# A change to a kernel

A Trainium2 kernel in Tile for eight cores. Each change is traced through the code before it is run; then its result is given, and at the end why.

## The inputs

From the reference program:

~~~python
kernel_name = 'mk_adj_resnorm_d1_adj_r2_4fe635'
_drawn_inputs = setup_float32
def setup_float32(seed: int=0):
    np.random.seed(seed)
    _w = jnp.asarray
    def _rec_inputs():
        import jax
        import jax.numpy as jnp
        _gk = jax.random.key(0)
        x = 7.22e-05 + 1 * jax.random.normal(jax.random.fold_in(_gk, 1), (32, 256, 256), jnp.float32)
        _a = jax.random.bernoulli(jax.random.fold_in(_gk, 2), 0.0625, (32, 256, 256))
        _a = jnp.logical_or(_a, jnp.swapaxes(_a, -1, -2))
        _a = jnp.logical_or(_a, jnp.eye(256, dtype=bool))
        _af = _a.astype(jnp.float32)
        _af = _af * jax.random.uniform(jax.random.fold_in(_gk, 3), (32, 256, 256), jnp.float32, 0.05, 1)
        adj = _af
        return (x, adj)
    x, adj = _rec_inputs()
    def _L0_gnn_setup():
        import jax, jax.numpy as jnp
        import numpy as np
        EMBED_DIM = 256
        NUM_HEADS = 8
        HEAD_DIM = EMBED_DIM // NUM_HEADS
        SCALE = HEAD_DIM ** (-0.5)
        B, S = (16, 512)
        key = jax.random.key(0)
        ks = jax.random.split(key, 12)
        init = lambda k, shape: jax.random.normal(k, shape, dtype=jnp.float32) * EMBED_DIM ** (-0.5)
        return {'x': jax.random.normal(ks[0], (B, S, EMBED_DIM), dtype=jnp.float32), 'adj_matrix': jax.random.uniform(ks[1], (B, S, S), dtype=jnp.float32), 'bond_matrix': jax.random.uniform(ks[2], (B, S, S), dtype=jnp.float32), 'Wq': init(ks[3], (EMBED_DIM, EMBED_DIM)), 'bq': jnp.zeros((EMBED_DIM,), jnp.float32), 'Wk': init(ks[4], (EMBED_DIM, EMBED_DIM)), 'bk': jnp.zeros((EMBED_DIM,), jnp.float32), 'Wv': init(ks[5], (EMBED_DIM, EMBED_DIM)), 'bv': jnp.zeros((EMBED_DIM,), jnp.float32), 'Wo': init(ks[6], (EMBED_DIM, EMBED_DIM)), 'bo': jnp.zeros((EMBED_DIM,), jnp.float32), 'seq_len': S}
    _L0_gnn_all = _L0_gnn_setup()
    _L0_gnn_in = {k: v for k, v in _L0_gnn_all.items() if k in ('Wq', 'bq', 'Wk', 'bk', 'Wv', 'bv', 'Wo', 'bo')}
    del _L0_gnn_all
    return {'x': x, 'adj': adj, 'L0_gnn_Wq': _L0_gnn_in['Wq'], 'L0_gnn_bq': _L0_gnn_in['bq'], 'L0_gnn_Wk': _L0_gnn_in['Wk'], 'L0_gnn_bk': _L0_gnn_in['bk'], 'L0_gnn_Wv': _L0_gnn_in['Wv'], 'L0_gnn_bv': _L0_gnn_in['bv'], 'L0_gnn_Wo': _L0_gnn_in['Wo'], 'L0_gnn_bo': _L0_gnn_in['bo']}
def setup_float32(seed=0):
    import zlib
    import numpy as np
    out = dict(_drawn_inputs(seed))
    spreads = {'L0_gnn_bq': (0.0, 0.457),
     'L0_gnn_bk': (0.0, 0.57),
     'L0_gnn_bv': (0.0, 0.1),
     'L0_gnn_bo': (0.0, 0.1)}
    factors = {}
    for name, (base, spread) in spreads.items():
        noise = np.random.default_rng([zlib.crc32(name.encode()), seed]).standard_normal(out[name].shape)
        drawn = base * np.exp(spread * noise) if base else spread * noise
        out[name] = jnp.asarray(drawn.astype(out[name].dtype))
    for name, factor in factors.items():
        out[name] = (out[name] * factor).astype(out[name].dtype)
    return out
def setup_inputs():
    return {k: jnp.asarray(v).astype(jnp.bfloat16) for k, v in setup_float32(0).items()}
~~~

## The kernel

This version passes the check below.

~~~python
from concourse import mybir
from concourse.masks import make_identity
from concourse.replica_groups import (
    CoreAddress,
    get_dma_mask_from_physical,
    logical_to_physical_core_id,
)
BF16 = mybir.dt.bfloat16
F32 = mybir.dt.float32
AF = mybir.ActivationFunctionType
ALU = mybir.AluOpType
AX = mybir.AxisListType
POOL = mybir.EngineType.Pool
SP = mybir.EngineType.SP
B, S, E, H, D = 4, 256, 256, 8, 32
EPS = 1e-5
SCALE2 = 2.0 * D ** -0.5
CORES = ("core_a", "core_b", "hbm")
def input_shard_spec():
    return {"x": (CORES, None, None), "adj": (CORES, None, None)}
def route_to_rank0(arm):
    rank = arm.logical % 8
    me = logical_to_physical_core_id(arm.logical, 0)
    dst = logical_to_physical_core_id(arm.logical - rank, 0)
    to = CoreAddress.from_physical(dst)
    return rank, to.pnc, to.rid, get_dma_mask_from_physical(me, dst)
def arrivals_at_rank0(arm):
    dst = logical_to_physical_core_id(arm.logical, 0)
    return sum(
        get_dma_mask_from_physical(logical_to_physical_core_id(arm.logical + r, 0), dst).bit_count()
        for r in range(1, 8)
    )
def kernel(tc, ins, outs):
    nc = tc.nc
    x, adj, out = ins["x"], ins["adj"], outs[0]
    L = B - 1
    with (
        tc.sbuf_pool(name="const", bufs=1) as const,
        tc.sbuf_pool(name="work", bufs=2) as work,
        tc.psum_pool(name="ps_s", bufs=2) as ps_s,
        tc.psum_pool(name="ps_m", bufs=3) as ps_m,
        tc.psum_pool(name="ps_c", bufs=1) as ps_c,
    ):
        xa = const.tile([128, B, 2, 2, E], BF16, name="xa")
        wn = {k: const.tile([128, 2, E], BF16, name=f"wn_{k}") for k in "qkvo"}
        wT = {k: const.tile([128, 2, E], BF16, name=f"wT_{k}") for k in "qkvo"}
        bias = const.tile([128, 4, 2], BF16, name="bias")
        bo2 = const.tile([128, E], BF16, name="bo2")
        ones = const.tile([128, 128], BF16, name="ones")
        half = const.tile([128, 2], F32, name="half")
        eps = const.tile([128, 1], F32, name="eps")
        ident = const.tile([128, 128], BF16, name="ident")
        cent = const.tile([128, 2, E], BF16, name="cent")
        warm = const.tile([128, 256], BF16, name="warm")
        xaT = [const.tile([128, 2, 2, S], BF16, name=f"xaT{b}") for b in range(B)]
        qT = [[const.tile([128, S], BF16, name=f"qT{b}{g}") for g in range(2)] for b in range(B)]
        kT = [[const.tile([128, S], BF16, name=f"kT{b}{g}") for g in range(2)] for b in range(B)]
        va = [const.tile([128, 2, H, D + 1], BF16, name=f"va{b}") for b in range(B)]
        rall = const.tile([128, B, 2, H], F32, name="rall")
        y = [const.tile([128, 2, E], BF16, name=f"y{b}") for b in range(L)]
        ylast = [const.tile([128, E], BF16, name=f"ylast{j}") for j in range(2)]
        land = const.tile([128, L, 7, 2, E], BF16, name="land")
        landlast = const.tile([128, 2, 7, E], BF16, name="landlast")
        def load(i, src, b0, b1):
            nc.sync.dma_start(
                out=xa[:, b0:b1, i], in_=src[b0:b1].rearrange("b (j p) e -> p b j e", p=128)
            )
        def load_w(k):
            nc.sync.dma_start(
                out=wn[k][:], in_=ins[f"L0_gnn_W{k}"][:, :].rearrange("(g p) e -> p g e", p=128)
            )
        nc.scalar.preload_act_table_set("natural_log_exp_and_others")
        nc.vector.memset(warm[:], 0.0)
        load(0, x, 0, 1)
        load_w("q")
        load_w("k")
        load(1, adj, 0, 1)
        load_w("v")
        load(0, x, 1, 2)
        load(1, adj, 1, 2)
        load_w("o")
        load(0, x, 2, 3)
        load(0, x, 3, 4)
        load(1, adj, 2, 3)
        load(1, adj, 3, 4)
        def load_bias(i):
            src = ins[f"L0_gnn_b{'qkvo'[i]}"]
            nc.gpsimd.dma_start(out=bias[:, i], in_=src[:].rearrange("(g p) -> p g", p=128))
        make_identity(nc, ident[:])
        load_bias(0)
        load_bias(1)
        load_bias(2)
        load_bias(3)
        nc.vector.memset(ones[:], 1.0)
        nc.vector.memset(bo2[:], 0.0)
        nc.gpsimd.memset(half[:], -0.5)
        nc.gpsimd.memset(eps[:], EPS)
        for b in range(B):
            nc.gpsimd.memset(va[b][:, :, :, D : D + 1], 1.0)
        nc.gpsimd.memset(cent[:], -1.0 / E)
        for g in range(2):
            nc.gpsimd.tensor_scalar(
                cent[:, g, g * 128 : (g + 1) * 128], ident[:], -1.0 / E, None, op0=ALU.add
            )
        def act_copy(o, i):
            nc.scalar.activation(o, i, AF.Copy)
        def dve_copy(o, i):
            nc.vector.tensor_copy(o, i)
        def transposes(p, src):
            for ec in range(2):
                for j in range(2):
                    nc.tensor.transpose(
                        p[:, ec, j * 128 : (j + 1) * 128], src[:, j, ec * 128 : (ec + 1) * 128], ident[:]
                    )
        def transpose4(dst, src, copy):
            p = ps_m.tile([128, 2, 256], BF16, name="pt4", tag="m")
            transposes(p, src)
            copy(dst, p[:])
        def transpose_xa(b, copy):
            p = ps_m.tile([128, 2, 2, 256], BF16, name="pt8", tag="m")
            for i in range(2):
                transposes(p[:, i], xa[:, b, i])
            copy(xaT[b][:], p[:])
        def proj_qk(which, b, gs, eng):
            i = "qk".index(which)
            dst = (qT, kT)[i][b]
            p = ps_m.tile([128, len(gs), S], F32, name="pq", tag="m")
            for n, g in enumerate(gs):
                for ec in range(2):
                    nc.tensor.matmul(
                        p[:, n], wT[which][:, ec, g * 128 : (g + 1) * 128], xaT[b][:, 0, ec],
                        start=ec == 0, stop=ec == 1,
                    )
            for n, g in enumerate(gs):
                bp = bias[:, i, g : g + 1]
                if eng == "act":
                    nc.scalar.activation(dst[g][:], p[:, n], AF.Identity, bias=bp)
                else:
                    nc.vector.tensor_scalar(dst[g][:], p[:, n], bp, None, op0=ALU.add)
        def proj_v(b, copy):
            p = ps_m.tile([128, 2, H, D], F32, name="pv", tag="m")
            for kc in range(2):
                for ec in range(2):
                    nc.tensor.matmul(
                        p[:, kc], xaT[b][:, 0, ec, kc * 128 : (kc + 1) * 128], wT["v"][:, ec],
                        start=ec == 0, stop=ec == 1,
                    )
            copy(va[b][:, :, :, 0:D], p[:])
        def prep_out(copy):
            p = ps_m.tile([128, 2, E], F32, name="pw", tag="m")
            for fc in range(2):
                for g in range(2):
                    nc.tensor.matmul(
                        p[:, fc], wn["o"][:, g, fc * 128 : (fc + 1) * 128], cent[:, g], start=g == 0, stop=g == 1
                    )
            copy(wT["o"][:], p[:])
        def prep_bias():
            p = ps_m.tile([1, E], F32, name="pb", tag="m")
            for g in range(2):
                nc.tensor.matmul(p[:], bias[:, 2, g : g + 1], wT["o"][:, g], start=g == 0, stop=False)
            for g in range(2):
                nc.tensor.matmul(p[:], bias[:, 3, g : g + 1], cent[:, g], start=False, stop=g == 1)
            dve_copy(bo2[0:1, :], p[:])
        def unit_mm(b, u):
            if b < L:
                s = ps_s.tile([128, 2, 2, S], F32, name="s", tag="s")
                for kc in range(2):
                    for hh in range(2):
                        g, r = divmod(2 * u + hh, 4)
                        rw = slice(32 * r, 32 * r + 32)
                        nc.tensor.matmul(
                            s[:, hh, kc], kT[b][g][rw, kc * 128 : (kc + 1) * 128], qT[b][g][rw, :],
                            start=True, stop=True,
                        )
            else:
                j, a = divmod(u, 2)
                s = ps_s.tile([128, 2, 2, 2, 128], F32, name="s2", tag="s")
                for g in range(2):
                    for kc in range(2):
                        for rr in range(2):
                            r = 2 * a + rr
                            rw = slice(32 * r, 32 * r + 32)
                            nc.tensor.matmul(
                                s[:, rr, g, kc], kT[b][g][rw, kc * 128 : (kc + 1) * 128],
                                qT[b][g][rw, j * 128 : (j + 1) * 128], start=True, stop=True,
                            )
            return s
        def unit_mult(b, u, s):
            if b < L:
                m = work.tile([128, 2, 2, S], BF16, name="m", tag="sm", bufs=3)
                nc.vector.tensor_tensor(
                    m[:], s[:], xaT[b][:, 1].unsqueeze(1).to_broadcast([128, 2, 2, S]), op=ALU.mult
                )
                return m
            j, a = divmod(u, 2)
            m = work.tile([128, 4, 2, 128], BF16, name="m2", tag="sm", bufs=3)
            n = 2 if u == 3 else 4
            for i in range(0, 4, n):
                nc.vector.tensor_tensor(
                    m[:, i : i + n], s[:].rearrange("p r g k q -> p (r g) k q")[:, i : i + n],
                    xaT[b][:, 1, :, j * 128 : (j + 1) * 128].unsqueeze(1).to_broadcast([128, n, 2, 128]),
                    op=ALU.mult,
                )
            return m
        def unit_exp(b, u, m, pT):
            if b < L:
                nc.scalar.activation(pT[:, 2 * u : 2 * u + 2], m[:], AF.Exp, scale=SCALE2)
                return
            j, a = divmod(u, 2)
            n = 2 if u == 3 else 4
            for i in range(0, 4, n):
                nc.scalar.activation(
                    pT[:, j, 4 * a + i : 4 * a + i + n], m[:, i : i + n], AF.Exp, scale=SCALE2
                )
        def pv_mm(b, j, pT, c, rows):
            for r in rows:
                for g in range(2):
                    h = 4 * g + r
                    for kc in range(2):
                        lhs = pT[:, h, kc, j * 128 : (j + 1) * 128] if b < L else pT[:, j, 2 * r + g, kc]
                        nc.tensor.matmul(c[:, h], lhs, va[b][:, kc, h], start=kc == 0, stop=kc == 1)
        def pv_norm(b, j, c, cn):
            r = rall[:, b, j].unsqueeze(2)
            nc.vector.reciprocal(r, c[:, :, D : D + 1])
            nc.vector.tensor_tensor(
                cn.rearrange("p (h d) -> p h d", d=D), c[:, :, 0:D], r.to_broadcast([128, H, D]), op=ALU.mult
            )
        def pv(b, j, pT, cn):
            c = ps_c.tile([128, H, D + 1], F32, name="c", tag="c")
            pv_mm(b, j, pT, c, range(4))
            pv_norm(b, j, c, cn)
        def ctx_T(js, cns, copy):
            n = 128 * len(js)
            pt = ps_m.tile([128, 2, n], BF16, name="pt", tag="m")
            for i in range(len(js)):
                for g in range(2):
                    nc.tensor.transpose(
                        pt[:, g, i * 128 : (i + 1) * 128], cns[i][:, g * 128 : (g + 1) * 128], ident[:]
                    )
            cT = work.tile([128, 2, n], BF16, name="cT", tag="cT")
            copy(cT[:], pt[:])
            return cT
        def out_res(b, js):
            o = ps_m.tile([128, len(js), E], F32, name="o", tag="m")
            for i, j in enumerate(js):
                for ec in range(2):
                    nc.tensor.matmul(
                        o[:, i], xaT[b][:, 0, ec, j * 128 : (j + 1) * 128], cent[:, ec],
                        start=i + ec == 0, stop=False,
                    )
                nc.tensor.matmul(o[:, i], ones[:], bo2[:], start=False, stop=False)
            return o
        def out_ctx(o, cT):
            for i in range(o.shape[1]):
                for g in range(2):
                    nc.tensor.matmul(
                        o[:, i], cT[:, g, i * 128 : (i + 1) * 128], wT["o"][:, g],
                        start=False, stop=g == 1 and i == o.shape[1] - 1,
                    )
        def norm_pool(b, o):
            oc = work.tile([128, 2, E], F32, name="oc", tag="oc")
            act_copy(oc[:], o[:])
            sq = work.tile([128, 2, E], F32, name="sq", tag="sq")
            ss = work.tile([128, 2], F32, name="ss", tag="ss")
            nc.gpsimd.tensor_tensor(sq[:], oc[:], oc[:], op=ALU.mult)
            w = E // 2
            while w:
                dst = sq[:, :, 0:w] if w > 1 else ss[:].unsqueeze(2)
                nc.gpsimd.tensor_tensor(dst, sq[:, :, 0:w], sq[:, :, w : 2 * w], op=ALU.add)
                w //= 2
            nc.gpsimd.tensor_scalar(ss[:], ss[:], 1.0 / E, EPS, op0=ALU.mult, op1=ALU.add)
            nc.gpsimd.tensor_tensor(ss[:], ss[:], half[:], op=ALU.pow)
            nc.gpsimd.tensor_tensor(
                y[b][:], oc[:], ss[:].unsqueeze(2).to_broadcast([128, 2, E]), op=ALU.mult
            )
        def stats_act(b, o):
            sq = work.tile([128, E], F32, name="sqa", tag="sqa")
            ss = work.tile([128, 2], F32, name="ssa", tag="ssa")
            for j in range(2):
                nc.scalar.activation(sq[:], o[:, j], AF.Square, accum_out=ss[:, j : j + 1])
            nc.gpsimd.tensor_scalar(ss[:], ss[:], 1.0 / E, EPS, op0=ALU.mult, op1=ALU.add)
            nc.gpsimd.tensor_tensor(ss[:], ss[:], half[:], op=ALU.pow)
            return ss
        def scale_act(b, o, ss):
            for j in range(2):
                nc.scalar.activation(y[b][:, j], o[:, j], AF.Copy, scale=ss[:, j : j + 1])
        def norm_dve(o, dst):
            st = work.tile([128, 6], F32, name="st", tag="st")
            mv = work.tile([128, 2], F32, name="mv", tag="mv")
            nc.vector.bn_stats(st[:], o)
            nc.vector.bn_aggr(mv[:], st[:])
            nc.scalar.activation(mv[:, 1:2], mv[:, 1:2], AF.Ln, bias=eps[:])
            nc.scalar.activation(mv[:, 1:2], mv[:, 1:2], AF.Exp, scale=-0.5)
            nc.vector.tensor_scalar(dst, o, mv[:, 0:1], mv[:, 1:2], op0=ALU.subtract, op1=ALU.mult)
        def norm_act(o, dst):
            sq = work.tile([128, E], F32, name="sql", tag="sqa")
            ss = work.tile([128, 1], F32, name="ssl", tag="ssl")
            nc.scalar.activation(sq[:], o, AF.Square, accum_out=ss[:])
            nc.scalar.activation(ss[:], ss[:], AF.Ln, scale=1.0 / E, bias=eps[:])
            nc.scalar.activation(ss[:], ss[:], AF.Exp, scale=-0.5)
            nc.scalar.activation(dst, o, AF.Copy, scale=ss[:])
        with tc.collective(
            replica_groups=[list(range(8))], shared_outs=[land[:], landlast[:]], sems=B + 1
        ) as cc:
            waited = []
            def ship(sem, src, mine, slot, landing, theirs):
                for arm in tc.SwitchCoreId([POOL, SP], n=128):
                    rank, pnc, rid, mask = route_to_rank0(arm)
                    if rank:
                        cc.remote_dma(
                            slot(rank - 1), src, remote_sem=cc.sems[sem],
                            pid=pnc, routing_id=rid, dma_engine_mask=mask,
                        )
                    else:
                        if not waited:
                            cc.wait_entry_barrier(synchronizes=[land[:], landlast[:]])
                        nc.sync.dma_start(out=mine, in_=src)
                        cc.wait_inc(cc.sems[sem], arrivals_at_rank0(arm), acquire=[landing])
                        for dst, part in theirs:
                            nc.sync.dma_start(out=dst, in_=part)
                waited.append(1)
            out_bj = out.rearrange("(r b) (j p) e -> b j p r e", b=B, p=128)
            def ship_batch(b):
                ship(
                    b, y[b][:], out[b].rearrange("(j p) e -> p j e", p=128),
                    lambda r: land[:, b, r], land[:, b],
                    [(out_bj[b, j][:, 1:8], land[:, b, :, j]) for j in range(2)],
                )
            def ship_last(j):
                ship(
                    L + j, ylast[j][:], out[L, j * 128 : (j + 1) * 128],
                    lambda r: landlast[:, j, r], landlast[:, j],
                    [(out_bj[L, j][:, 1:8], landlast[:, j])],
                )
            pTs, cns, hold = {}, {}, {}
            def attend_pv(p, j):
                if j == 0:
                    cns[p] = work.tile([128, 2, E], BF16, name="cn", tag="cn")
                pv(p, j, pTs[p], cns[p][:, j])
            def attend_T(p, copy):
                hold[p] = ctx_T((0, 1), [cns[p][:, 0], cns[p][:, 1]], copy)
            def attend_out(p):
                o = out_res(p, (0, 1))
                out_ctx(o, hold[p])
                norm_pool(p, o)
                ship_batch(p)
            def last_cn(j):
                cns[L, j] = work.tile([128, E], BF16, name="cnl", tag="cnl")
                return cns[L, j][:]
            def warmup(n):
                wp = ps_m.tile([128, 256], F32, name="wp", tag="m")
                for _ in range(n):
                    nc.tensor.matmul(wp[:], warm[:, 0:128], warm[:], start=True, stop=True)
            def side(b, u):
                if b == 0:
                    if u == 0:
                        proj_qk("q", 0, (1,), "act")
                        proj_qk("k", 0, (1,), "act")
                        transpose4(wT["v"][:], wn["v"], act_copy)
                    if u == 1:
                        transpose_xa(1, dve_copy)
                        proj_v(0, act_copy)
                    if u == 2:
                        proj_qk("q", 1, (0, 1), "act")
                        proj_qk("k", 1, (0, 1), "dve")
                    if u == 3:
                        prep_out(dve_copy)
                        proj_v(1, act_copy)
                    return
                p = b - 1
                if b < L:
                    if u == 0:
                        if p > 0:
                            attend_out(p - 1)
                        transpose_xa(b + 1, dve_copy)
                        if p == 0:
                            prep_bias()
                    if u == 1:
                        proj_qk("q", b + 1, (0, 1), "act")
                        attend_pv(p, 0)
                    if u == 2:
                        proj_qk("k", b + 1, (0, 1), "act")
                        attend_pv(p, 1)
                    if u == 3:
                        attend_T(p, dve_copy)
                        proj_v(b + 1, act_copy)
                else:
                    if u == 0:
                        attend_out(p - 1)
                        attend_pv(p, 0)
                    if u == 1:
                        attend_pv(p, 1)
                        attend_T(p, dve_copy)
                        hold["o"] = out_res(p, (0, 1))
                    if u == 2:
                        out_ctx(hold["o"], hold[p])
                        hold["ss"] = stats_act(p, hold["o"])
                        pv(L, 0, pTs[L], last_cn(0))
                    if u == 3:
                        hold["c"] = ps_c.tile([128, H, D + 1], F32, name="c", tag="c")
                        pv_mm(L, 1, pTs[L], hold["c"], (0, 1))
            with tc.manual_schedule(
                engines={mybir.EngineType.PE, mybir.EngineType.DVE, mybir.EngineType.Activation}
            ):
                warmup(10)
                transpose4(xaT[0][:, 0], xa[:, 0, 0], dve_copy)
                warmup(2)
                transpose4(wT["q"][:], wn["q"], act_copy)
                warmup(1)
                transpose4(wT["k"][:], wn["k"], dve_copy)
                warmup(1)
                transpose4(xaT[0][:, 1], xa[:, 0, 1], dve_copy)
                proj_qk("q", 0, (0,), "act")
                proj_qk("k", 0, (0,), "dve")
                units = [(b, u) for b in range(B) for u in range(4)]
                s_next = unit_mm(0, 0)
                for i, (b, u) in enumerate(units):
                    if u == 0:
                        if b < L:
                            pTs[b] = work.tile([128, H, 2, S], BF16, name="pT", tag="pT")
                        else:
                            pTs[b] = work.tile([128, 2, H, 2, 128], BF16, name="pT2", tag="pT")
                    m = unit_mult(b, u, s_next)
                    if i + 1 < len(units):
                        s_next = unit_mm(*units[i + 1])
                    side(b, u)
                    unit_exp(b, u, m, pTs[b])
                cT = ctx_T((0,), [cns[L, 0][:]], dve_copy)
                o = [out_res(L, (j,)) for j in range(2)]
                out_ctx(o[0], cT)
                norm_dve(o[0][:, 0], ylast[0][:])
                ship_last(0)
                pv_mm(L, 1, pTs[L], hold["c"], (2, 3))
                scale_act(L - 1, hold["o"], hold["ss"])
                ship_batch(L - 1)
                pv_norm(L, 1, hold["c"], last_cn(1))
                cT = ctx_T((1,), [cns[L, 1][:]], dve_copy)
                out_ctx(o[1], cT)
                norm_act(o[1][:, 0], ylast[1][:])
                ship_last(1)
~~~

## The check

Each version is built for the chip and then run in the instruction-level simulator with its race detector on. The run must end, and the outputs must be finite and agree with the reference within bounds. A version can fail by a data race, a semaphore race, a deadlock, NaN or inf, wrong values, a read of memory that it has not written, or a refusal by the build. The simulator fills memory that was never written with NaN and refuses most reads of bytes that still belong to an earlier tile. Tile gives a tile its slot at its first write; tiles of one tag take their slots in the order in which the code first writes them, while other ready work may be reordered; a deadlock over slots is found when the kernel is built.

## Change 1, to the kernel above

~~~diff
--- before.py
+++ after.py
@@ -121,6 +121,11 @@
             for i in range(2):
                 transposes(p[:, i], xa[:, b, i])
             copy(xaT[b][:], p[:])
+        def transpose_w(k, g, copy):
+            p = ps_m.tile([128, 2, 128], BF16, name="ptw", tag="m")
+            for ec in range(2):
+                nc.tensor.transpose(p[:, ec], wn[k][:, g, ec * 128 : (ec + 1) * 128], ident[:])
+            copy(wT[k][:, :, g * 128 : (g + 1) * 128], p[:])
         def proj_qk(which, b, gs, eng):
             i = "qk".index(which)
             dst = (qT, kT)[i][b]
@@ -160,7 +165,7 @@
                 nc.tensor.matmul(p[:], bias[:, 2, g : g + 1], wT["o"][:, g], start=g == 0, stop=False)
             for g in range(2):
                 nc.tensor.matmul(p[:], bias[:, 3, g : g + 1], cent[:, g], start=False, stop=g == 1)
-            dve_copy(bo2[0:1, :], p[:])
+            act_copy(bo2[0:1, :], p[:])
         def unit_mm(b, u):
             if b < L:
                 s = ps_s.tile([128, 2, 2, S], F32, name="s", tag="s")
@@ -225,8 +230,12 @@
             nc.vector.tensor_tensor(
                 cn.rearrange("p (h d) -> p h d", d=D), c[:, :, 0:D], r.to_broadcast([128, H, D]), op=ALU.mult
             )
-        def pv(b, j, pT, cn):
-            c = ps_c.tile([128, H, D + 1], F32, name="c", tag="c")
+        def pv_tile(alt=False):
+            if alt:
+                return ps_m.tile([128, H, D + 1], F32, name="cm", tag="m")
+            return ps_c.tile([128, H, D + 1], F32, name="c", tag="c")
+        def pv(b, j, pT, cn, alt=False):
+            c = pv_tile(alt)
             pv_mm(b, j, pT, c, range(4))
             pv_norm(b, j, c, cn)
         def ctx_T(js, cns, copy):
@@ -281,6 +290,13 @@
             nc.gpsimd.tensor_scalar(ss[:], ss[:], 1.0 / E, EPS, op0=ALU.mult, op1=ALU.add)
             nc.gpsimd.tensor_tensor(ss[:], ss[:], half[:], op=ALU.pow)
             return ss
+        def norm_mixed(b, o):
+            oc = work.tile([128, 2, E], F32, name="oc", tag="oc")
+            ss = stats_act(b, o)
+            act_copy(oc[:], o[:])
+            nc.gpsimd.tensor_tensor(
+                y[b][:], oc[:], ss[:].unsqueeze(2).to_broadcast([128, 2, E]), op=ALU.mult
+            )
         def scale_act(b, o, ss):
             for j in range(2):
                 nc.scalar.activation(y[b][:, j], o[:, j], AF.Copy, scale=ss[:, j : j + 1])
@@ -333,16 +349,15 @@
                     [(out_bj[L, j][:, 1:8], landlast[:, j])],
                 )
             pTs, cns, hold = {}, {}, {}
-            def attend_pv(p, j):
+            def attend_pv(p, j, alt=False):
                 if j == 0:
                     cns[p] = work.tile([128, 2, E], BF16, name="cn", tag="cn")
-                pv(p, j, pTs[p], cns[p][:, j])
+                pv(p, j, pTs[p], cns[p][:, j], alt)
             def attend_T(p, copy):
                 hold[p] = ctx_T((0, 1), [cns[p][:, 0], cns[p][:, 1]], copy)
-            def attend_out(p):
-                o = out_res(p, (0, 1))
-                out_ctx(o, hold[p])
-                norm_pool(p, o)
+            def attend_out(p, norm):
+                out_ctx(hold["o", p], hold[p])
+                norm(p, hold["o", p])
                 ship_batch(p)
             def last_cn(j):
                 cns[L, j] = work.tile([128, E], BF16, name="cnl", tag="cnl")
@@ -352,29 +367,32 @@
                 for _ in range(n):
                     nc.tensor.matmul(wp[:], warm[:, 0:128], warm[:], start=True, stop=True)
             def side(b, u):
-                if b == 0:
-                    if u == 0:
+                p = b - 1
+                if u == 0:
+                    if b == 0:
+                        transpose_w("q", 1, act_copy)
+                        transpose_w("k", 1, act_copy)
                         proj_qk("q", 0, (1,), "act")
                         proj_qk("k", 0, (1,), "act")
-                        transpose4(wT["v"][:], wn["v"], act_copy)
+                        return
+                    if p > 0:
+                        attend_out(p - 1, norm_pool if b < L else norm_mixed)
+                    if b < L:
+                        transpose_xa(b + 1, dve_copy)
+                    proj_v(b, act_copy)
+                    if b == 1:
+                        prep_bias()
+                elif b == 0:
                     if u == 1:
                         transpose_xa(1, dve_copy)
-                        proj_v(0, act_copy)
+                        transpose4(wT["v"][:], wn["v"], act_copy)
                     if u == 2:
                         proj_qk("q", 1, (0, 1), "act")
                         proj_qk("k", 1, (0, 1), "dve")
                     if u == 3:
                         prep_out(dve_copy)
-                        proj_v(1, act_copy)
-                    return
-                p = b - 1
-                if b < L:
-                    if u == 0:
-                        if p > 0:
-                            attend_out(p - 1)
-                        transpose_xa(b + 1, dve_copy)
-                        if p == 0:
-                            prep_bias()
+                        proj_v(0, act_copy)
+                elif b < L:
                     if u == 1:
                         proj_qk("q", b + 1, (0, 1), "act")
                         attend_pv(p, 0)
@@ -383,35 +401,30 @@
                         attend_pv(p, 1)
                     if u == 3:
                         attend_T(p, dve_copy)
-                        proj_v(b + 1, act_copy)
+                        hold["o", p] = out_res(p, (0, 1))
                 else:
-                    if u == 0:
-                        attend_out(p - 1)
+                    if u == 1:
                         attend_pv(p, 0)
-                    if u == 1:
-                        attend_pv(p, 1)
+                        attend_pv(p, 1, alt=True)
+                        hold["o", p] = out_res(p, (0, 1))
+                    if u == 2:
                         attend_T(p, dve_copy)
-                        hold["o"] = out_res(p, (0, 1))
-                    if u == 2:
-                        out_ctx(hold["o"], hold[p])
-                        hold["ss"] = stats_act(p, hold["o"])
+                        out_ctx(hold["o", p], hold[p])
+                        hold["ss"] = stats_act(p, hold["o", p])
                         pv(L, 0, pTs[L], last_cn(0))
                     if u == 3:
-                        hold["c"] = ps_c.tile([128, H, D + 1], F32, name="c", tag="c")
+                        hold["c"] = pv_tile(alt=True)
                         pv_mm(L, 1, pTs[L], hold["c"], (0, 1))
             with tc.manual_schedule(
                 engines={mybir.EngineType.PE, mybir.EngineType.DVE, mybir.EngineType.Activation}
             ):
                 warmup(10)
                 transpose4(xaT[0][:, 0], xa[:, 0, 0], dve_copy)
-                warmup(2)
-                transpose4(wT["q"][:], wn["q"], act_copy)
-                warmup(1)
-                transpose4(wT["k"][:], wn["k"], dve_copy)
-                warmup(1)
-                transpose4(xaT[0][:, 1], xa[:, 0, 1], dve_copy)
+                transpose_w("q", 0, act_copy)
+                transpose_w("k", 0, dve_copy)
                 proj_qk("q", 0, (0,), "act")
                 proj_qk("k", 0, (0,), "dve")
+                transpose4(xaT[0][:, 1], xa[:, 0, 1], dve_copy)
                 units = [(b, u) for b in range(B) for u in range(4)]
                 s_next = unit_mm(0, 0)
                 for i, (b, u) in enumerate(units):
@@ -431,7 +444,7 @@
                 norm_dve(o[0][:, 0], ylast[0][:])
                 ship_last(0)
                 pv_mm(L, 1, pTs[L], hold["c"], (2, 3))
-                scale_act(L - 1, hold["o"], hold["ss"])
+                scale_act(L - 1, hold["o", L - 1], hold["ss"])
                 ship_batch(L - 1)
                 pv_norm(L, 1, hold["c"], last_cn(1))
                 cT = ctx_T((1,), [cns[L, 1][:]], dve_copy)
~~~

### Trace

1. Hunks in diff order.
- `transpose_w`: new `ps_m` tile `ptw`, [128, 2, 128] BF16 (512 B), tag "m"; writes half g of `wT[k]`.
- `prep_bias`: the copy into `bo2[0:1, :]` moves from DVE to Activation.
- `pv_tile(alt)`: a `pv` accumulator can now be `cm`, [128, 8, 33] F32, tag "m" of `ps_m`, in place of tag "c".
- `norm_mixed`: new; tiles `oc`, `sqa`, `ssa`; the `y[b]` product on Pool.
- `attend_pv` passes `alt`; `attend_out` uses `hold["o", p]`, made earlier.
- `side`: `proj_v`, transposes and `out_res` move to other units; at b = 3 the u = 1 second pv and the u = 3 `hold["c"]` use `alt=True`.
- Prologue: q and k weights transposed by halves, some warmups gone, adj transposed later.
- Tail: key renamed to `hold["o", L - 1]`.

2. PSUM size. Tag "s" is 2 × 4096 B (4 banks), tag "m" 3 slots of at most 2048 B (3 banks), tag "c" 1 bank: 8 banks in all. `cm` is 8·33·4 = 1056 B, within one bank. `ptw` fits as well. No space is lacking.

3. Does `transpose_w` give the layout that `proj_qk` reads? `wn[p, g, e]` holds row g·128+p. The block `wn[k][:, g, ec*128:...]` transposed goes to `wT[k][:, ec, g*128:...]`, which equals `transposes` with j = g. For g = 0, `proj_qk("q", 0, (0,))` reads `wT["q"][:, ec, 0:128]`, written just above it. For g = 1, `side(0, 0)` writes the half before `proj_qk("q", 0, (1,))`. The operand dtypes are BF16 into a BF16 PSUM tile, each transpose block 128 columns wide, so pairs are aligned. The layout agrees.

4. Adj for batch 0: `xaT[0][:, 1]` is now transposed after the g = 0 projections, but still before the loop; `unit_mult(0, 0)` is its first reader. `unit_mm(0, 0)` reads only heads 0 and 1, in `qT[0][0]` and `kT[0][0]`; heads 4 to 7 (g = 1) are first read by `unit_mm(0, 2)`, issued in iteration u = 1, after `side(0, 0)`. Written first in each case.

5. `proj_v` moves. `wT["v"]` is written at (0, 1) and `proj_v(0)` runs at (0, 3). `proj_v(b)` for b = 1, 2, 3 runs at (b, 0), with `xaT[b]` made at (b−1, 0) or (0, 1). `va[0]` is read first at (1, 1), `va[2]` at (3, 1), `va[3]` at (3, 2). All writers precede.

6. `bo2`: DVE memset of the whole tile, then Activation writes row 0, then `out_res(0)` reads at (1, 3). Different engines now touch it, but Tile draws the WAW and RAW dependencies from the tile accesses. The source `p` is F32 PSUM, which the Trainium skill lets ScalarE read. `prep_bias` needs `wT["o"]` from `prep_out` at (0, 3) and stands at (1, 0). Covered.

7. `hold["o", p]` held open between units: `out_res` with `start=i + ec == 0` clears bits only in its own bank (the Trainium skill's PSUM page: the zero region is one bank times the quadrants written), and live tiles never share a bank. `out_ctx` then adds with `start=False`. At (1, 3) it is made for p = 0, used at (2, 0) by `attend_out(0, norm_pool)`; at (2, 3) for p = 1, used at (3, 0) by `norm_mixed`. No second "m" tile is first written in between, since `unit_mm` uses tag "s" and `attend_out` comes first in `side`. These trips need few slots.

8. `norm_mixed(1)`: `stats_act` fills both columns of `ss` by `accum_out`, Pool scales them and takes the power, `act_copy` fills `oc`, Pool reads only SBUF and writes `y[1]`. The -1/E centring in `cent` already removes the mean, as `norm_pool` assumes. Values stay right.

9. b = 3, u = 1: `pv(2, 0)` in "c", `pv(2, 1)` in `cm`, then `out_res(2)` in "m". `cm` is finished by `pv_norm` on DVE in the same unit. u = 2: `ctx_T` takes a `pt`, which a DVE copy frees; `out_ctx` finishes o2 on PE and `stats_act` reads it. o2 itself stays live: its last reader is `scale_act(L - 1, hold["o", L - 1], hold["ss"])` in the tail. One "m" slot is taken.

10. b = 3, u = 3: `hold["c"] = pv_tile(alt=True)`; `pv_mm(L, 1, ..., (0, 1))` writes it. Its later accessors are `pv_mm(L, 1, ..., (2, 3))` and `pv_norm(L, 1, ...)`, both in the tail. A second "m" slot is taken. Formerly this tile lay in `ps_c`.

11. Tail by slots of "m" (three of them):
- `ctx_T((0,), ...)`: `pt` takes the third; its DVE copy to `cT` frees it.
- `out_res(L, (0,))`: o[0] takes the third slot. Live: o2, c, o[0].
- `out_res(L, (1,))`: o[1] needs a fourth.

Who can free one? The question is whether any of the three holders can finish before o[1] is written.
- c: needs `pv_mm(L, 1, ..., (2, 3))`, on PE, after `out_res(L, (1,))` in code order.
- o[0]: needs `out_ctx(o[0], cT)`, on PE, also after it, and then `norm_dve`.
- o2: needs `scale_act`, on Activation. Ahead of it on Activation stand `norm_dve`'s `AF.Ln` and `AF.Exp`, which read `mv` from `bn_stats` of o[0], which waits for `out_ctx(o[0], cT)` on PE, which stands behind `out_res(L, (1,))`.

All of this is inside `tc.manual_schedule(engines={PE, DVE, Activation})`, so these three engines keep the written order.

12. Could `scale_act` be lifted ahead of the two activations? Its inputs `hold["ss"]` and o2 are ready after (3, 2), so under a free scheduler it could go early and release o2. Activation is listed in the manual schedule, which is there to fix its order, so that way out is shut. The printed lines do not show how `manual_schedule` is implemented.

13. Count before the change, for comparison: o2, o[0] and o[1] made exactly three live "m" tiles, with c in `ps_c`. The last `pt` came after `scale_act` and `norm_dve` had freed two. The alt tile uses up the one slot that made the tail go through.

14. Remaining: the renamed tail key `hold["o", L - 1]` matches the one written at (3, 1) with p = 2. `ship` semaphores and landing slots are unchanged; `ship_batch(1)` still follows the writer of `y[1]`.

15. Weighing: values, layouts and space hold. The slot cycle of step 11 is met at build time: o[1] waits for a slot whose every holder waits, through PE order or Activation order, for work behind o[1]'s first write. The forecast is a deadlock over the "m" slots, certain if the manual order is kept on PE and Activation.

Verdict before the run: it deadlocks (chance of passing: 4 in 100).

### Result

The version deadlocked.

~~~text
concourse.bass_interp.DeadlockException: Deadlock detected!
Tile o_1125 (needed by I-1126, InstMatmult from kernel.py::256) is waiting for a slot of tag 'm' of pool 'ps_m' (bufs=3); all of that tag's slots are held by cm_1105, o_1045, o_1121.
If the tiles on a line above must be live at the same time, raise bufs= for their tag or give some of them another tag.
Core 0, ins I-1127, InstMatmult from kernel.py::256 deadlocked waiting for instruction I-1126, InstMatmult from kernel.py::256 to start in instruction I-1127
Core 0, ins I-1128, InstMatmult from kernel.py::260 deadlocked waiting for instruction I-1127, InstMatmult from kernel.py::256 to start in instruction I-1128
Core 0, ins I-1129, InstMatmult from kernel.py::265 deadlocked waiting for instruction I-1128, InstMatmult from kernel.py::260 to start in instruction I-1129
Core 0, ins I-1130, InstMatmult from kernel.py::265 deadlocked waiting for instruction I-1129, InstMatmult from kernel.py::265 to start in instruction I-1130
Core 0, ins I-1133, InstBNStats from kernel.py::306 deadlocked waiting for instruction I-1130, InstMatmult from kernel.py::265 to complete in instruction I-1133
Core 0, ins I-1134, InstBNStatsAggregate from kernel.py::307 deadlocked waiting for instruction I-1133, InstBNStats from kernel.py::306 to complete in instruction I-1134
Core 0, ins I-1135, InstActivation from kernel.py::308 deadlocked waiting for instruction I-1134, InstBNStatsAggregate from kernel.py::307 to complete in instruction I-1135
Core 0, ins I-1136, InstActivation from kernel.py::309 deadlocked waiting for instruction I-1134, InstBNStatsAggregate from kernel.py::307 to complete in instruction I-1136
Core 0, ins I-1136, InstActivation from kernel.py::309 deadlocked waiting for instruction I-1135, InstActivation from kernel.py::308 to complete in instruction I-1136
Core 0, ins I-1137, InstTensorScalarPtr from kernel.py::310 deadlocked wai
~~~

## Trying a fix

Step 11 found this fault: `o_1125` is o[1], and its three slots are held by `cm_1105` (c), `o_1045` (o2) and `o_1121` (o[0]). The repair must write o[1] after o[0]'s last read; placing it behind the second `pv_mm` keeps the change's alternate tile.

~~~diff
--- before.py
+++ after.py
@@ -440,9 +440,10 @@
                     unit_exp(b, u, m, pTs[b])
                 cT = ctx_T((0,), [cns[L, 0][:]], dve_copy)
-                o = [out_res(L, (j,)) for j in range(2)]
+                o = [out_res(L, (0,))]
                 out_ctx(o[0], cT)
                 norm_dve(o[0][:, 0], ylast[0][:])
                 ship_last(0)
                 pv_mm(L, 1, pTs[L], hold["c"], (2, 3))
+                o.append(out_res(L, (1,)))
                 scale_act(L - 1, hold["o", L - 1], hold["ss"])
                 ship_batch(L - 1)
~~~

The tail now holds o2, c and o[0]. `norm_dve` needs nothing behind o[1] and frees o[0], so o[1] finds a slot. `scale_act` and `pv_norm` then free two more before the last `pt`. No count exceeds three. Inputs and accumulation order of o[1] stay the same. The remaining risk is a second fault hidden by the build deadlock, perhaps in the moved work; the tracing found none. Chance of passing: 94 in 100.

The patched version passed the check.

The run confirms that every tile of tag "m" now gets a slot and that the values hold; the patched version was not run on a chip. The patch cures the fault and keeps `cm`, but the `out_res` matmuls of o[1] no longer stand ahead of `out_ctx(o[0], cT)` on PE. "The repair must write o[1] after o[0]'s last read" is too strict: another holder's release would do, or taking `pv_tile()` without `alt` at (3, 3).

## Why change 1 failed

A slot is freed only by its tile's last accessor, so some holder's last accessor must be able to run before the waiting tile's first write. This comes from the code and the message. Before the change the last half batch's accumulator had tag "c" of `ps_c`, so "m" held only o2 and the two `o` tiles of the tail, three in three slots. The change put that accumulator in "m" too, so o[1] is a fourth tile, and the last accessors of all three holders wait for work behind o[1]'s first write.

On a chip. The build stops while the instructions are being ordered, so no program exists and nothing reaches a chip.

The trace in hindsight. The forecast was right. Steps 11 and 13 hold and decide the case: the first gives the cycle, the second the slot that the alternate tile used up. On the doubt in step 12 about `manual_schedule`, the message shows PE held in written order, as I-1129 waits for I-1128 although they write different tiles. The printed part ends before `scale_act`, but `o_1045` still holds its slot, which fits Activation being held in written order too. The patched version leaves both orders in force and moves only the `out_res` matmuls of o[1].

To carry over. When a long-lived tile moves to another tag, count that tag's live tiles wherever it stays live. Where a first write finds every slot held, check that some holder's last accessor can run without waiting, through data or through an engine's written order, for that write or for work behind it.
